# A change to a kernel

A Trainium2 kernel in raw Bass. Each change is traced through the code before it is run; then its result is given, and at the end why.

## The inputs

From the reference program:

~~~python
kernel_name = 'mk_adaln_d1_jaxref_r8_610ca8'
~~~

The reference program's inputs, by name, type and shape:

~~~text
L0_attn_hidden_states: float32 [1, 1024, 512]
L0_attn_scales_q: float32 [4, 4096]
L0_attn_scales_k: float32 [4, 1024]
L0_attn_scales_v: float32 [4, 1024]
L0_attn_scales_o: float32 [32, 512]
L0_attn_qw_q: int32 [512, 4096]
L0_attn_qw_k: int32 [512, 1024]
L0_attn_qw_v: int32 [512, 1024]
L0_attn_qw_o: int32 [4096, 512]
L0_ffn_W_gate: float16 [1792, 512]
L0_ffn_W_up: float16 [1792, 512]
L0_ffn_W_down: float16 [512, 1792]
L0_c: float32 [1, 512]
L0_wmod: float32 [512, 3072]
~~~

## The kernel

This version passes the check below. Parts that the changes do not touch are left out, as marked.

~~~python
from contextlib import ExitStack
from concourse import mybir
ALU = mybir.AluOpType
ACT = mybir.ActivationFunctionType
AX = mybir.AxisListType
F32 = mybir.dt.float32
F32R = mybir.dt.float32r
BF16 = mybir.dt.bfloat16
F16 = mybir.dt.float16
I32 = mybir.dt.int32
P = 128
S, H = 1024, 512
NH, NKV, HD = 32, 8, 128
HPG = NH // NKV
M = 1792
KT = H // P
ST = S // P
QB = 512
NB = S // QB
TPB = QB // P
# ... lines 21 to 23 left out
JWK, JWV, JWQ, JWO = 0, 1, 2, 2 + HPG
SCALE = float(HD) ** -0.5
EPS = 1e-5
# ... lines 27 to 29 left out
def f32(ap):
    return ap.bitcast(F32)
class Allocator:
    def __init__(self, nc, ctx):
        self.nc, self.ctx = nc, ctx
    def sbuf(self, name, shape, dt=F32):
        return self.ctx.enter_context(self.nc.sbuf_tensor(name, shape, dt))
# ... lines 37 to 40 left out
    def psum(self, name, shape, dt=F32):
        return self.ctx.enter_context(self.nc.psum_tensor(name, shape, dt))
    def sem(self, name):
        return self.ctx.enter_context(self.nc.semaphore(name))
class Normalise:
    def __init__(self, al, tag, x, xn, z, shift, scale1, ident, hT_hi, hT_lo):
        self.x, self.xn, self.z, self.shift, self.scale1 = x, xn, z, shift, scale1
        self.ident, self.hT_hi, self.hT_lo = ident, hT_hi, hT_lo
# ... lines 49 to 52 left out
    def use(self, banks, columns=None):
        self.banks = banks
        if columns is not None:
            self.stats, self.mv, self.var, self.std, self.rstd, self.fix = columns
    def tokens_dve(self, dve, b):
        x, mv, var, std, rstd, fix = self.x, self.mv, self.var, self.std, self.rstd, self.fix
        tiles, half = range(b * TPB, (b + 1) * TPB), slice(b * TPB, (b + 1) * TPB)
        for i in tiles:
            dve.bn_stats(self.stats[:, i, :], x[:, i, :]).then_inc(self.stats_done, 1)
        for i in tiles:
            dve.wait_ge(self.stats_done, i + 1)
            dve.bn_aggr(mv[:, i, :], self.stats[:, i, :]).then_inc(self.aggr_done, 1)
        dve.wait_ge(self.aggr_done, (b + 1) * TPB)
        dve.tensor_scalar(var[:, half], mv[:, half, 1], EPS, None, ALU.add).then_inc(self.var_done, 1)
        step = 5 * b
        dve.wait_ge(self.std_done, b + 1)
        dve.reciprocal(rstd[:, half], std[:, half]).then_inc(self.rstd_done, 1)
        dve.wait_ge(self.rstd_done, step + 1)
        dve.tensor_tensor(fix[:, half], rstd[:, half], rstd[:, half], ALU.mult).then_inc(self.rstd_done, 1)
        dve.wait_ge(self.rstd_done, step + 2)
        dve.tensor_tensor(fix[:, half], fix[:, half], var[:, half], ALU.mult).then_inc(self.rstd_done, 1)
        dve.wait_ge(self.rstd_done, step + 3)
        dve.tensor_scalar(fix[:, half], fix[:, half], -0.5, 1.5, ALU.mult, ALU.add).then_inc(self.rstd_done, 1)
        dve.wait_ge(self.rstd_done, step + 4)
        dve.tensor_tensor(rstd[:, half], rstd[:, half], fix[:, half], ALU.mult).then_inc(self.rstd_done, 1)
        dve.wait_ge(self.rstd_done, step + 5)
        for i in tiles:
            dve.tensor_scalar(self.xn[:, i, :], x[:, i, :], mv[:, i, 0:1], rstd[:, i:i + 1],
                              ALU.subtract, ALU.mult).then_inc(self.xn_done, 1)
    def root_act(self, act, b):
        half = slice(b * TPB, (b + 1) * TPB)
        act.wait_ge(self.var_done, b + 1)
        act.activation(self.std[:, half], self.var[:, half], ACT.Sqrt).then_inc(self.std_done, 1)
    def piece_pe(self, pe, n):
        b, kt = n // KT, n % KT
        if kt == 0:
            pe.wait_ge(self.xn_done, (b + 1) * TPB)
        banks = len(self.banks)
        if n >= banks:
            pe.wait_ge(self.modulated, n - banks + 1)
        for t in range(TPB):
            mm = pe.transpose(self.banks[n % banks][:, t * P:(t + 1) * P],
                              self.xn[:, b * TPB + t, kt * P:(kt + 1) * P], self.ident[:, :])
        mm.then_inc(self.turned, 1)
    def piece_act(self, act, n):
        b, kt = n // KT, n % KT
        act.wait_ge(self.turned, n + 1)
        if n >= 2:
            act.wait_ge(self.lo_done, n - 1)
        act.activation(self.z[:, n % 2, :], self.banks[n % len(self.banks)], ACT.Identity,
                       bias=self.shift[:, kt:kt + 1], scale=self.scale1[:, kt:kt + 1]).then_inc(self.modulated, 1)
        act.wait_ge(self.modulated, n + 1)
        act.copy(self.hT_hi[:, kt, b * QB:(b + 1) * QB], self.z[:, n % 2, :]).then_inc(self.hi_done, 1)
    def piece_lo(self, eng, n):
        b, kt = n // KT, n % KT
        c = slice(b * QB, (b + 1) * QB)
        eng.wait_ge(self.hi_done, n + 1)
        eng.tensor_tensor(self.hT_lo[:, kt, c], self.z[:, n % 2, :], f32(self.hT_hi[:, kt, c]),
                          ALU.subtract).then_inc(self.lo_done, 1)
def chunks_of(n):
    b, t = n // (HPG * TPB), n % TPB
    first = n if b == 0 else HPG * TPB + 2 * (n - HPG * TPB)
    width = b * TPB + t + 1
    return [(first + k, TPB * k, min(TPB, width - TPB * k)) for k in range(b + 1)]
# ... lines 117 to 125 left out
def attention_phase(nc, hT_hi, hT_lo, acc, ident, masks, kT_hi, kT_lo, pT_hi, pT_lo, x, z2, norm2, gates, mod_cols, raw,
# ... lines 127 to 130 left out
    with ctx:
        al = Allocator(nc, ctx)
        sbuf, psum, sem = al.sbuf, al.psum, al.sem
        cosT, sinT = sbuf("cosT", [P, S]), sbuf("sinT", [P, S])
        v_hi, v_lo = sbuf("v_hi", [P, ST, HD], F32R), sbuf("v_lo", [P, ST, HD], F32R)
        kv_parts = [al.sbuf_shared(n, [P, KT, HD], [P, H]) for n in ("wk_hi", "wk_lo", "wv_hi", "wv_lo")]
        q_parts = [[al.sbuf_shared(f"wq_{n}{h}", [P, KT, HD], [P, H]) for n in ("hi", "lo")] for h in range(HPG)]
        (wk_hi, wk_lo, wv_hi, wv_lo), kv_places = [x[0] for x in kv_parts], [x[1] for x in kv_parts]
        wq_hi, wq_lo = [x[0][0] for x in q_parts], [x[1][0] for x in q_parts]
# ... lines 140 to 144 left out
        qT_hi, qT_lo = sbuf("qT_hi", [P, 2, QB], F32R), sbuf("qT_lo", [P, 2, QB], F32R)
        swapped, roped = sbuf("swapped", [P, QB]), sbuf("roped", [P, QB])
        cosed, sined = gates[:, 0, :], gates[:, 1, :]
        probs = sbuf("probs", [P, 2, S])
        vT = probs[:, 0, :]
        roped_k = sbuf("roped_k", [P, NB, QB])
        (ctx_hi, w_shift), (ctx_lo, w_scale1) = (al.sbuf_shared(n, [P, HPG, QB]) for n in ("ctx_hi", "ctx_lo"))
        ctx_full = sbuf("ctx_full", [P, QB])
        r_spread = z2
        neg_max = sbuf("neg_max", [P, 2])
        mod_sign, mod_mag = sbuf("mod_sign", [P, 2 * KT]), sbuf("mod_mag", [P, 2 * KT])
        row_sum = sbuf("row_sum", [P, 2, TPB])
        row_recip = sbuf("row_recip", [P, 2, TPB])
        ps = psum("ps", [P, 8, 512])
# ... lines 159 to 182 stand in the diff
        gate_ready, gate_copied = sem("gate_ready"), sem("gate_copied")
        residual_scaled = [sem("residual_scaled_pool"), sem("residual_scaled_dve")]
        residual_added = [sem(f"residual_added{b}") for b in range(NB)]
        tables_loaded = sem("tables_loaded")
        w_loaded = [sem("w_loaded0"), sem("w_loaded1")]
        w_dequant, w_hi_done, w_lo_done = sem("w_dequant"), sem("w_hi_done"), sem("w_lo_done")
        k_proj, k_swapped, k_cos, k_sin, k_roped, k_hi_done, k_lo_done = (
            sem(n) for n in ("k_proj", "k_swapped", "k_cos", "k_sin", "k_roped", "k_hi_done", "k_lo_done"))
        v_proj, v_copied, v_turned, v_hi_done, v_lo_done = (
            sem(n) for n in ("v_proj", "v_copied", "v_turned", "v_hi_done", "v_lo_done"))
        q_proj, q_swapped, q_cos, q_sin, q_roped, q_hi_done, q_lo_done = (
            sem(n) for n in ("q_proj", "q_swapped", "q_cos", "q_sin", "q_roped", "q_hi_done", "q_lo_done"))
        scores_ready, min_ready, probs_ready = sem("scores_ready"), sem("min_ready"), sem("probs_ready")
        turn_ready, turn_hi, turn_lo = sem("turn_ready"), sem("turn_hi"), sem("turn_lo")
        recip_ready, r_turned, r_copied = sem("recip_ready"), sem("r_turned"), sem("r_copied")
        ctx_ready, ctx_scaled, ctx_hi_done, ctx_lo_done = (
            sem(n) for n in ("ctx_ready", "ctx_scaled", "ctx_hi_done", "ctx_lo_done"))
        out_ready, out_added = sem("out_ready"), sem("out_added")
# ... lines 201 to 209 left out
        def jobs_in(g, u, last):
            before = sum(len(x) for x in JOBS_IN[:u])
            jobs = []
            for i, k in enumerate(JOBS_IN[u]):
# ... lines 214 to 220 left out
        def out_tile(g, u, t, first):
            if u == 0:
                return None if first else (1, t, g * ST - TPB + t, CTX)
            if (u - OUT_AT, t) in OUT_SLOTS:
                i = OUT_SLOTS.index((u - OUT_AT, t))
                return 0, i, g * ST + i, PROJ
# ... lines 227 to 237 left out
        def w_parts(k):
            if k == JWK:
                hi, lo = wk_hi, wk_lo
            elif k == JWV:
                hi, lo = wv_hi, wv_lo
            elif k < JWO:
                hi, lo = wq_hi[k - JWQ], wq_lo[k - JWQ]
            else:
                return wo_hi[k - JWO][:, :], wo_lo[k - JWO][:, :]
            return hi[:, :, :].rearrange("p t n -> p (t n)"), lo[:, :, :].rearrange("p t n -> p (t n)")
# ... lines 248 to 253 left out
        def wait_bank(eng, g, kind, number):
            at = USES.index((kind, number))
            if at < 2 and g == 0:
                return
            before, k = USES[at - 2]
            gb = g if at >= 2 else g - 1
            if before == "T":
                eng.wait_ge(turn_lo, gb * CHUNKS + k + 1)
            else:
                eng.wait_ge(r_copied, gb * UNITS + k + 1)
        def chunk(bank, nj):
            return TURN[bank][:, 0:nj * P].rearrange("p (j q) -> p j q", q=P)
# ... lines 266 to 271 stand in the diff
            eng.wait_ge(scaled, count)
            eng.tensor_tensor(acc[:, i, :], acc[:, i, :], x[:, i, :], ALU.add).then_inc(done, 1)
        @block.sync
        def _(sp):
            def load_job(g, k, slot):
                sp.dma_start(w_int[:, slot, :], wjobs[g, k]).then_inc(w_loaded[slot], 16)
                sp.dma_start(w_scale[:, slot, :], sjobs[g, k].partition_broadcast(P)).then_inc(w_loaded[slot], 16)
            def load_x(b, loaded):
                sp.dma_start(x[:, b * TPB:(b + 1) * TPB, :],
                             x_dram[b * QB:(b + 1) * QB, :].rearrange("(t p) n -> p t n", p=P)).then_inc(loaded[b], 16)
            def load_mod2(j):
                col, places, _ = MOD2[j]
                for kt in range(KT):
                    sp.dma_start(places[kt][:, :], wmod_dram[kt * P:(kt + 1) * P, col * H:(col + 1) * H])\
# ... lines 286 to 294 stand in the diff
            load_x(1, x_loaded)
            for k in range(1, AHEAD):
                if k >= 2:
                    sp.wait_ge(w_dequant, k - 1)
                load_job(0, k, k % 2)
                if k == 1:
                    sp.dma_start(cosT[:, :], cos_dram).then_inc(tables_loaded, 16)
                    sp.dma_start(sinT[:, :], sin_dram).then_inc(tables_loaded, 16)
            for g, k, number, slot in all_jobs(0, False)[:2]:
                sp.wait_ge(w_dequant, number - 1)
                load_job(g, k, slot)
            def body(g, first, last):
# ... lines 307 to 309 left out
                for u in range(UNITS):
# ... lines 311 to 314 left out
                    if last and u in MOD2_LOAD:
                        j = MOD2_LOAD.index(u)
                        if j == 0:
                            sp.wait_ge(v_proj, NKV * NB)
                        elif j == 1:
                            sp.wait_ge(mod2_sums, KT)
                        else:
                            sp.wait_ge(q_proj, g * UNITS + HPG + 2 * (j - 1))
                        load_mod2(j)
                if last:
                    sp.wait_ge(ctx_ready, NKV * UNITS)
                    for b in range(NB):
# ... lines 327 to 332 left out
        def _(pool):
            pool.memset(ones[:, :], 1.0).then_inc(ones_ready, 1)
            def w_lo(number, k, slot):
                hi, lo = w_parts(k)
                pool.wait_ge(w_hi_done, number + 1)
                pool.tensor_tensor(lo, w_full[:, slot, :], f32(hi), ALU.subtract).then_inc(w_lo_done, 1)
            def q_add(unit):
                pool.wait_ge(q_sin, unit + 1)
                pool.tensor_tensor(roped[:, :], cosed, sined, ALU.add).then_inc(q_roped, 1)
            def ctx_lo_part(g, u):
# ... lines 343 to 354 stand in the diff
            pool.memset(f32(pT_lo[:, 7, 2 * P:3 * P]), 0.0).then_inc(ctx_lo_done, 1)
            for k in (4, 5):
                w_lo(k, k, k % 2)
            q_add(0)
            pool.memset(acc[:, :, :], 0.0).then_inc(out_added, 1)
            def body(g, first, last):
                for u in range(UNITS):
                    if not (last and u == UNITS - 1):
                        pool.wait_ge(q_lo_done, g * UNITS + u + 1)
                        q_add(g * UNITS + u + 1)
                    for w in range(UNITS):
                        if ctx_split_slot(w)[0] == u:
                            ctx_lo_part(g, w)
                    for _, k, number, slot in jobs_in(g, u, last):
                        w_lo(number, k, slot)
                ctx_lo_part(g, UNITS - 2)
                if last:
# ... lines 372 to 381 left out
                    pool.wait_ge(norm2.lo_done, 2)
                    for n in range(2, KT):
                        norm2.piece_lo(pool, n)
            over_groups(body)
        @block.scalar
        def _(act):
            def w_hi(number, k, slot):
                act.wait_ge(w_dequant, number + 1)
                act.copy(w_parts(k)[0], w_full[:, slot, :]).then_inc(w_hi_done, 1)
            def swap_halves(src):
                act.copy(swapped[0:64, :], src[64:128, :])
                return act.copy(swapped[64:128, :], src[0:64, :])
            def q_swap(unit, src):
                act.wait_ge(q_proj, unit + 1)
                swap_halves(src).then_inc(q_swapped, 1)
            def q_hi(unit, u):
                act.wait_ge(q_roped, unit + 1)
                act.copy(qT_hi[:, u % 2, :], roped[:, :]).then_inc(q_hi_done, 1)
            def turn(g, n):
                for c, j0, nj in chunks_of(n):
                    act.wait_ge(turn_ready, g * CHUNKS + c + 1)
                    act.copy(turned_parts(n, j0, nj)[0], chunk(bank_of("T", c), nj)).then_inc(turn_hi, 1)
            def r_copy(g, u):
# ... lines 405 to 407 left out
                act.copy(r_spread[:, u % 2, :], TURN[bank_of("R", u)]).then_inc(r_copied, 1)
            def ctx_hi_part(g, u):
# ... lines 410 to 412 left out
                act.copy(ctx_hi[:, u % HPG, :], ctx_full[:, :]).then_inc(ctx_hi_done, 1)
            def k_swap(g, half):
                act.wait_ge(k_proj, g * NB + half + 1)
                if half:
                    act.wait_ge(k_sin, g * NB + half)
                swap_halves(KEYS[half]).then_inc(k_swapped, 1)
            def k_hi(g, half):
                act.wait_ge(k_roped, g * NB + half + 1)
                act.copy(kT_hi[:, half * QB:(half + 1) * QB], roped_k[:, half, :]).then_inc(k_hi_done, 1)
            def v_copy(g, half):
                act.wait_ge(v_proj, g * NB + half + 1)
                act.copy(vT[:, half * QB:(half + 1) * QB], VALUES[half]).then_inc(v_copied, 1)
            def v_hi_part(g):
                act.wait_ge(v_turned, g + 1)
# ... lines 427 to 457 stand in the diff
                    width = (u // HPG * TPB + t + 1) * P
                    more = not (last and u == UNITS - 1)
                    if t == 0 and more:
                        q_swap(g * UNITS + u + 1, PROJ)
                    if n >= 2:
                        turn(g, n - 2)
                    if u and t == 2:
                        r_copy(g, u - 1)
                    act.wait_ge(min_ready, g * TILES + n + 1)
                    act.activation(probs[:, n % 2, 0:width], SCORES[n % 2][:, 0:width], ACT.Exp,
                                   bias=neg_max[:, n % 2:n % 2 + 1], scale=-1.0,
                                   accum_out=row_sum[:, u % 2, t:t + 1]).then_inc(probs_ready, 1)
                    if t == 1 and more:
                        q_hi(g * UNITS + u + 1, u + 1)
# ... lines 472 to 475 left out
                    if 2 <= t < 2 + len(jobs):
                        _, k, number, slot = jobs[t - 2]
                        w_hi(number, k, slot)
                ctx_hi_part(g, UNITS - 2)
                if not last:
                    k_swap(g + 1, 0)
                    k_swap(g + 1, 1)
                turn(g, TILES - 2)
                if not last:
                    k_hi(g + 1, 0)
                    v_copy(g + 1, 0)
                turn(g, TILES - 1)
                r_copy(g, UNITS - 1)
                if not last:
                    k_hi(g + 1, 1)
                    v_copy(g + 1, 1)
# ... lines 492 to 494 left out
                else:
                    for j in range(2):
                        act.wait_ge(gate_ready, j + 1)
                        act.copy(gates[:, j, :], GATE_ROWS[j]).then_inc(gate_copied, 1)
                    norm2.root_act(act, 0)
                    for n in range(KT):
                        norm2.piece_act(act, n)
# ... lines 502 to 504 left out
        def _(dve):
            def dequant(g, k, number, slot, count):
                dve.wait_ge(w_loaded[slot], count * 32)
                if not (isinstance(number, int) and number < 2):
                    dve.wait_ge(w_lo_done, number - 1)
                dve.scalar_tensor_tensor(out=w_full[:, slot, :], in0=w_int[:, slot, :], scalar=-ZERO,
                                         in1=w_scale[:, slot, :], op0=ALU.add, op1=ALU.mult).then_inc(w_dequant, 1)
            def q_rope(unit, u, src, first=False):
                c = slice(u // HPG * QB, (u // HPG + 1) * QB)
                dve.wait_ge(q_swapped, unit + 1)
                if not first:
                    dve.wait_ge(q_roped, unit)
                dve.scalar_tensor_tensor(out=cosed, in0=src, scalar=-SCALE, in1=cosT[:, c],
                                         op0=ALU.mult, op1=ALU.mult).then_inc(q_cos, 1)
                dve.scalar_tensor_tensor(out=sined, in0=swapped[:, :], scalar=-SCALE, in1=sinT[:, c],
                                         op0=ALU.mult, op1=ALU.mult).then_inc(q_sin, 1)
            def q_lo_part(unit, u):
                dve.wait_ge(q_hi_done, unit + 1)
                dve.tensor_tensor(qT_lo[:, u % 2, :], roped[:, :], f32(qT_hi[:, u % 2, :]),
                                  ALU.subtract).then_inc(q_lo_done, 1)
            def k_rope(g, half):
# ... lines 526 to 528 left out
                dve.tensor_tensor(roped_k[:, half, :], KEYS[half], cosT[:, c], ALU.mult).then_inc(k_cos, 1)
                if not isinstance(g, int) or g:
                    dve.wait_ge(q_roped, g * UNITS + 1)
                dve.tensor_tensor(sined, swapped[:, :], sinT[:, c], ALU.mult).then_inc(k_sin, 1)
                dve.wait_ge(k_cos, i)
                dve.wait_ge(k_sin, i)
                dve.tensor_tensor(roped_k[:, half, :], roped_k[:, half, :], sined, ALU.add).then_inc(k_roped, 1)
                dve.wait_ge(k_roped, i)
            def k_lo_part(g, half):
                c = slice(half * QB, (half + 1) * QB)
                dve.wait_ge(k_hi_done, g * NB + half + 1)
                dve.tensor_tensor(kT_lo[:, c], roped_k[:, half, :], f32(kT_hi[:, c]),
                                  ALU.subtract).then_inc(k_lo_done, 1)
            def v_lo_part(g):
                dve.wait_ge(v_hi_done, g + 1)
                dve.tensor_tensor(v_lo[:, :, :].rearrange("p t d -> p (t d)"), VTURN,
                                  f32(v_hi[:, :, :].rearrange("p t d -> p (t d)")), ALU.subtract).then_inc(v_lo_done, 1)
            def turn(g, n):
                for c, j0, nj in chunks_of(n):
                    hi, lo = turned_parts(n, j0, nj)
                    dve.wait_ge(turn_hi, g * CHUNKS + c + 1)
                    dve.tensor_tensor(lo, chunk(bank_of("T", c), nj), f32(hi), ALU.subtract).then_inc(turn_lo, 1)
            def recip(g, u):
# ... lines 552 to 554 left out
                dve.reciprocal(row_recip[:, u % 2, :], row_sum[:, u % 2, :]).then_inc(recip_ready, 1)
            def ctx_scale(g, u):
# ... lines 557 to 559 left out
                dve.tensor_tensor(ctx_full[:, :], CTX, r_spread[:, u % 2, :], ALU.mult).then_inc(ctx_scaled, 1)
            def out_add(number, tile, src):
                dve.wait_ge(out_ready, number + 1)
                dve.tensor_tensor(acc[:, tile, :], src, acc[:, tile, :], ALU.add).then_inc(out_added, 1)
            def weigh(rows, kt, total, sums, count):
                if kt == 0:
                    dve.tensor_scalar(total, rows, c_silu[:, kt:kt + 1], None, ALU.mult).then_inc(sums, 1)
                else:
                    dve.wait_ge(sums, count)
                    dve.scalar_tensor_tensor(out=total, in0=rows, scalar=c_silu[:, kt:kt + 1], in1=total,
                                             op0=ALU.mult, op1=ALU.add).then_inc(sums, 1)
            def mod2_sum(j, kt):
                _, places, total = MOD2[j]
                dve.wait_ge(mod2_loaded[j], 16 * KT)
                weigh(places[kt][:, :], kt, total, mod2_sums, j * KT + kt)
            def mod2_columns():
                gates, rest = slice(0, 2 * KT), slice(2 * KT, 3 * KT)
                dve.wait_ge(mod2_ready, 1)
                dve.tensor_scalar(mod_sign[:, :], PROJ[:, gates], 0.0, 2.0, ALU.is_ge, ALU.mult).then_inc(mod2_steps, 1)
                dve.tensor_scalar(mod_mag[:, :], PROJ[:, gates], -1.0, None, ALU.mult).then_inc(mod2_steps, 1)
                dve.tensor_copy(mod_cols[:, rest], PROJ[:, rest]).then_inc(mod2_steps, 1)
                dve.tensor_scalar(mod_cols[:, 3 * KT:4 * KT], PROJ[:, 3 * KT:4 * KT], 1.0, None,
                                  ALU.add).then_inc(mod2_steps, 1)
                dve.wait_ge(mod2_steps, 4)
                dve.tensor_tensor(mod_mag[:, :], mod_mag[:, :], PROJ[:, gates], ALU.max).then_inc(mod2_steps, 1)
                dve.wait_ge(mod2_steps, 5)
                dve.tensor_scalar(mod_mag[:, :], mod_mag[:, :], 0.25, None, ALU.max).then_inc(mod2_steps, 1)
# ... lines 587 to 623 stand in the diff
                    u, t = n // TPB, n % TPB
                    width = (u // HPG * TPB + t + 1) * P
                    more = not (last and u == UNITS - 1)
                    if t == 0 and u:
                        recip(g, u - 1)
                    dve.wait_ge(scores_ready, g * TILES + n + 1)
                    dve.tensor_reduce(neg_max[:, n % 2:n % 2 + 1], SCORES[n % 2][:, 0:width], AX.X,
                                      ALU.min).then_inc(min_ready, 1)
                    if pending is not None:
                        b, i, number, bank = pending
                        if first and number == 0:
                            dve.wait_ge(out_added, 1)
                        out_add(number, b * TPB + i, bank)
                    pending = out_tile(g, u, t, first)
                    if t == 0 and more:
                        q_rope(g * UNITS + u + 1, (u + 1) % UNITS, PROJ)
                    if t == 2 and more:
                        q_lo_part(g * UNITS + u + 1, u + 1)
                    jobs = jobs_in(g, u, last)
                    if 1 <= t < 1 + len(jobs):
                        gj, k, number, slot = jobs[t - 1]
                        before = sum(len(x) for x in JOBS_IN[:u]) + t - 1
                        dequant(gj, k, number, slot, AHEAD // 2 + g * (JOBS // 2) + before // 2 + 1)
# ... lines 647 to 666 left out
                dve.tensor_tensor(ctx_lo[:, HPG - 1, :], ctx_full[:, :], f32(ctx_hi[:, HPG - 1, :]),
                                  ALU.subtract).then_inc(ctx_lo_done, 1)
# ... lines 669 to 691 left out
        def _(pe):
            def projected(out, w_hi, w_lo, b, tiles=range(KT)):
                c = slice(b * QB, (b + 1) * QB)
                for kt in tiles:
                    pe.matmul(out, w_hi[:, kt, :], hT_hi[:, kt, c], start=(kt == 0), stop=False)
                    pe.matmul(out, w_hi[:, kt, :], hT_lo[:, kt, c], start=False, stop=False)
                    mm = pe.matmul(out, w_lo[:, kt, :], hT_hi[:, kt, c], start=False, stop=(kt == KT - 1))
                return mm
            def scores(g, n):
# ... lines 701 to 705 left out
                if n == 0:
                    pe.wait_ge(k_lo_done, (g + 1) * NB)
# ... lines 708 to 717 left out
            def turn(g, n):
                pe.wait_ge(probs_ready, g * TILES + n + 1)
                for c, j0, nj in chunks_of(n):
# ... lines 721 to 724 left out
                    for j in range(nj):
                        mm = pe.transpose(TURN[bank_of("T", c)][:, j * P:(j + 1) * P],
                                          probs[:, n % 2, (j0 + j) * P:(j0 + j + 1) * P], ident[:, :])
                    mm.then_inc(turn_ready, 1)
            def turn_recips(g, u):
                pe.wait_ge(recip_ready, g * UNITS + u + 1)
                wait_bank(pe, g, "R", u)
                for t in range(TPB):
                    mm = pe.transpose(TURN[bank_of("R", u)][:, t * P:(t + 1) * P],
                                      row_recip[:, u % 2, t:t + 1].to_broadcast([P, P]), ident[:, :])
                mm.then_inc(r_turned, 1)
            def times_v(g, u, side):
# ... lines 737 to 743 left out
                c = slice(side * 2 * P, (side + 1) * 2 * P)
                tiles = b * TPB + 2 * side + 2
                for j in range(tiles):
                    at = j + TPB * (1 - b)
                    pe.matmul(CTX[:, c], v_hi[:, j, :], pT_hi[:, at, c], start=(j == 0), stop=False)
                    pe.matmul(CTX[:, c], v_hi[:, j, :], pT_lo[:, at, c], start=False, stop=False)
                    mm = pe.matmul(CTX[:, c], v_lo[:, j, :], pT_hi[:, at, c], start=False, stop=(j == tiles - 1))
                if side == 1:
                    mm.then_inc(ctx_ready, 1)
            def project_out(tt, out):
                q = slice(tt * P, (tt + 1) * P)
                for h in range(HPG):
                    pe.matmul(out, ctx_hi[:, h, q], wo_hi[h][:, :], start=(h == 0), stop=False)
                    pe.matmul(out, ctx_hi[:, h, q], wo_lo[h][:, :], start=False, stop=False)
                    mm = pe.matmul(out, ctx_lo[:, h, q], wo_hi[h][:, :], start=False, stop=(h == HPG - 1))
                mm.then_inc(out_ready, 1)
            def keys(g):
                for half in range(NB):
                    projected(KEYS[half], wk_hi, wk_lo, half).then_inc(k_proj, 1)
            def values(g, half):
                if half == 0 and not (isinstance(g, int) and g == 0):
                    pe.wait_ge(probs_ready, g * TILES)
                projected(VALUES[half], wv_hi, wv_lo, half).then_inc(v_proj, 1)
            def turn_values(g):
                pe.wait_ge(v_copied, (g + 1) * NB)
                for j in range(ST):
                    mm = pe.transpose(VTURN[:, j * P:(j + 1) * P], vT[:, j * P:(j + 1) * P], ident[:, :])
                mm.then_inc(v_turned, 1)
            def mod_columns(out, sums, ready):
                for j, rows in enumerate(sums):
                    for kt in range(KT):
# ... lines 775 to 798 stand in the diff
            pe.wait_ge(w_lo_done, AHEAD)
            pe.wait_ge(ctx_lo_done, 1)
            scores(0, 0)
            def output(g, u, t, first):
                tile = out_tile(g, u, t, first)
                if tile is not None:
                    b, i, number, bank = tile
                    if i == 0:
                        pe.wait_ge(ctx_lo_done, 1 + (g * UNITS + HPG if b == 0 else g * UNITS))
# ... lines 808 to 812 left out
            def queries(g, u, t, last):
                quarters = q_quarters(u, t, last)
                if quarters:
                    w = (u + 2) % UNITS
                    if quarters[0] == 0:
# ... lines 818 to 821 left out
                        if u + 2 >= UNITS:
                            k = JWQ + w % HPG
                            number = [x[2] for x in all_jobs(g, last) if x[1] == k][0]
                            pe.wait_ge(w_lo_done, number + 1)
                    mm = projected(PROJ, wq_hi[w % HPG], wq_lo[w % HPG], w // HPG, quarters)
                    if quarters[-1] == KT - 1:
                        mm.then_inc(q_proj, 1)
            def body(g, first, last):
                for n in range(TILES):
# ... lines 831 to 840 left out
                    if u:
                        output(g, u, t, first)
# ... lines 843 to 863 left out
                else:
# ... lines 865 to 867 left out
                    for j in range(2):
                        for kt in range(KT):
                            col = mod_cols[:, j * KT + kt:j * KT + kt + 1]
                            mm = pe.matmul(GATE_ROWS[j][:, kt * P:(kt + 1) * P], col.to_broadcast([P, P]), ident[:, :],
# ... lines 872 to 880 left out
def ffn_phase(nc, hT_hi, hT_lo, x, norm2, gate, raw, loaded, ffn_dram, out_dram):
    ctx = ExitStack()
    with ctx:
        al = Allocator(nc, ctx)
        sbuf, psum, sem = al.sbuf, al.psum, (lambda n: al.sem("ffn_" + n))
# ... lines 886 to 891 left out
        ps = psum("ffn_ps", [P, 8, 512])
        gu_cast, down_cast, gate_up, silued, product, hi_done, lo_done, down = (
# ... lines 894 to 898 left out
        def over_steps(eng, body, first=0, after=None):
# ... lines 900 to 974 left out
        def _(pe):
            for n in range(KT, NB * KT):
                norm2.piece_pe(pe, n)
            def project(b, i, s):
# ... lines 979 to 985 left out
                for a in range(2):
                    for kt in range(KT):
                        pe.matmul(ps[:, 2 * s + a, :], w_gu[s][:, a * KT + kt, :], hT_hi[:, kt, c],
                                  start=(kt == 0), stop=False)
                        mm = pe.matmul(ps[:, 2 * s + a, :], w_gu[s][:, a * KT + kt, :], hT_lo[:, kt, c],
                                       start=False, stop=(kt == KT - 1))
                mm.then_inc(gate_up, 1)
            def project_down(m, s, first=False, last=False):
                pe.wait_ge(lo_done, m + 1)
                for t in range(TPB):
                    q = slice(t * P, (t + 1) * P)
                    pe.matmul(ps[:, 4 + t, :], mid_hi[s][:, q], w_down[s][:, :], start=first, stop=False)
                    mm = pe.matmul(ps[:, 4 + t, :], mid_lo[s][:, q], w_down[s][:, :], start=False, stop=last)
                mm.then_inc(down, 1)
            def body(b, i, s):
# ... lines 1001 to 1004 left out
                first = isinstance(i, int) and i == 0
# ... lines 1006 to 1013 left out
def build(nc, x, wmod, c, wjobs, sjobs, ffn, cos, sin, ident_dram, masks_dram, r_scratch, out):
    ctx = ExitStack()
    with ctx:
        al = Allocator(nc, ctx)
        hT_hi, hT_lo = al.sbuf("hT_hi", [P, KT, S], F32R), al.sbuf("hT_lo", [P, KT, S], F32R)
        acc = al.sbuf("acc", [P, ST, H])
        ident = al.sbuf("ident", [P, P])
        masks = al.sbuf("masks", [P, 2, P], BF16)
        mod_cols = al.sbuf("mod_cols", [P, 4 * KT])
        gates, z2 = al.sbuf("gates", [P, 2, H]), al.sbuf("z2", [P, 2, QB])
# ... lines 1024 to 1078 left out
~~~

## The check

Each version is built for the chip and then run in the instruction-level simulator with its race detector on. The run must end, and the outputs must be finite and agree with the reference within bounds. A version can fail by a data race, a semaphore race, a deadlock, NaN or inf, wrong values, a read of memory that it has not written, or a refusal by the build. The simulator fills memory that was never written with NaN and refuses most reads of bytes that still belong to an earlier tile.

## Change 1, to the kernel above

~~~diff
--- before.py
+++ after.py
@@ -159,24 +159,29 @@
         SCORES = [ps[:, 0:2, :].rearrange("p a n -> p (a n)"), ps[:, 2:4, :].rearrange("p a n -> p (a n)")]
         TURN, CTX, PROJ = [ps[:, 4, :], ps[:, 5, :]], ps[:, 6, :], ps[:, 7, :]
         xn = acc
-        z = probs[:, 0, :].rearrange("p (a n) -> p a n", n=QB)
         mod1_rows = probs[:, 1, :].rearrange("p (a n) -> p a n", n=H)
         c_col, c_silu, ones = sbuf("c_col", [P, KT]), sbuf("c_silu", [P, KT]), sbuf("ones", [P, 1])
         mod1 = sbuf("mod1", [P, 2 * KT])
         columns = [sbuf("ln_" + n, [P, ST, k] if k else [P, ST])
                    for n, k in (("stats", 6), ("mv", 2), ("var", 0), ("std", 0), ("rstd", 0), ("fix", 0))]
-        norm = Normalise(al, "n1_", x, xn, z, mod1[:, 0:KT], mod1[:, KT:2 * KT], ident, hT_hi, hT_lo)
-        norm.use(TURN, columns)
+        ln_stats, ln_mv, ln_var, ln_std, ln_rstd, ln_fix = columns
+        PIECES = [TURN[0], TURN[1], ps[:, 1, :], ps[:, 3, :]]
+        PIECE_Z = [probs[:, 0, 0:QB], probs[:, 0, QB:S], z2[:, 0, :], z2[:, 1, :]]
         norm2.use(TURN, columns)
         MOD2 = [(2, kv_places, roped_k[:, 0, :]),
                 (5, kv_places, roped_k[:, 1, :]),
                 (3, q_places[0], w_scale[:, 0, :]),
                 (4, q_places[1], w_scale[:, 1, :])]
         MOD2_LOAD, MOD2_SUM = (0, 3, 4, 5), (2, 4, 6, 7)
-        c_loaded, consts_loaded, wmod_loaded = sem("c_loaded"), sem("consts_loaded"), sem("wmod_loaded")
+        c_loaded, consts_loaded = sem("c_loaded"), sem("consts_loaded")
+        shift_loaded, scale_loaded = sem("shift_loaded"), sem("scale_loaded")
+        n1_stats, n1_aggr, n1_var, n1_std, n1_rstd, n1_xn, n1_turned = (
+            sem("n1_" + n) for n in ("stats", "aggr", "var", "std", "rstd", "xn", "turned"))
+        n1_z, n1_hi, n1_lo_even, n1_lo_odd = (sem("n1_" + n) for n in ("z", "hi", "lo_even", "lo_odd"))
+        scale_sums, shift_scaled = sem("scale_sums"), sem("shift_scaled")
         x_loaded = [sem(f"x_loaded{b}") for b in range(NB)]
         silu_done, ones_ready = sem("silu_done"), sem("ones_ready")
-        mod1_sums, mod1_ready, mod1_copied = sem("mod1_sums"), sem("mod1_ready"), sem("mod1_copied")
+        shift_sums, mod1_ready, mod1_copied = sem("shift_sums"), sem("mod1_ready"), sem("mod1_copied")
         mod2_loaded = [sem(f"mod2_loaded{j}") for j in range(len(MOD2))]
         mod2_sums, mod2_ready, mod2_steps = sem("mod2_sums"), sem("mod2_ready"), sem("mod2_steps")
         x_again = [sem(f"x_again{b}") for b in range(NB)]
@@ -266,6 +271,13 @@
         KEYS, VALUES = [ps[:, 0, :], ps[:, 1, :]], [ps[:, 2, :], ps[:, 3, :]]
         GATE_ROWS = [PROJ, TURN[1]]
         VTURN = ps[:, 4:6, :].rearrange("p a n -> p (a n)")
+        def piece_at(n):
+            return n % KT, slice(n // KT * QB, (n // KT + 1) * QB)
+        def piece_lo(eng, n, done):
+            kt, c = piece_at(n)
+            eng.wait_ge(n1_z, n + 1)
+            eng.wait_ge(n1_hi, n + 1)
+            eng.tensor_tensor(hT_lo[:, kt, c], PIECE_Z[n % KT], f32(hT_hi[:, kt, c]), ALU.subtract).then_inc(done, 1)
         def gate_tile(eng, i, scaled):
             eng.tensor_tensor(acc[:, i, :], acc[:, i, :], gates[:, 0, :], ALU.mult).then_inc(scaled, 1)
         def add_x(eng, i, scaled, count, done):
@@ -286,9 +298,9 @@
                         .then_inc(mod2_loaded[j], 16)
             sp.dma_start(c_col[:, :], c_dram).then_inc(c_loaded, 16)
             load_x(0, x_loaded)
-            for j, w in enumerate((w_shift, w_scale1)):
+            for j, (w, loaded) in enumerate(((w_shift, shift_loaded), (w_scale1, scale_loaded))):
                 sp.dma_start(w[:, :, :], wmod_dram[:, j * H:(j + 1) * H].rearrange("(t p) n -> p t n", p=P))\
-                    .then_inc(wmod_loaded, 16)
+                    .then_inc(loaded, 16)
             sp.dma_start(ident[:, :], ident_dram).then_inc(consts_loaded, 16)
             sp.dma_start(masks[:, :, :], masks_dram).then_inc(consts_loaded, 16)
             load_job(0, 0, 0)
@@ -343,12 +355,23 @@
                 pool.wait_ge(ctx_hi_done, g * UNITS + u + 1)
                 pool.tensor_tensor(ctx_lo[:, u % HPG, :], ctx_full[:, :], f32(ctx_hi[:, u % HPG, :]),
                                    ALU.subtract).then_inc(ctx_lo_done, 1)
+            for kt in range(1, KT):
+                if kt == 1:
+                    so_far = w_shift[:, 0, :]
+                else:
+                    so_far = mod1_rows[:, 0, :]
+                    pool.wait_ge(shift_sums, kt - 1)
+                pool.wait_ge(shift_scaled, kt + 1)
+                pool.tensor_tensor(mod1_rows[:, 0, :], so_far, w_shift[:, kt, :], ALU.add).then_inc(shift_sums, 1)
             w_lo(0, 0, 0)
-            for n in range(KT):
-                norm.piece_lo(pool, n)
-            for k in (1, 2, 3):
-                w_lo(k, k, k % 2)
-            pool.wait_ge(norm.lo_done, NB * KT)
+            piece_lo(pool, 0, n1_lo_even)
+            piece_lo(pool, 2, n1_lo_even)
+            w_lo(1, 1, 1)
+            w_lo(2, 2, 0)
+            piece_lo(pool, 4, n1_lo_even)
+            piece_lo(pool, 6, n1_lo_even)
+            w_lo(3, 3, 1)
+            pool.wait_ge(n1_lo_odd, KT)
             pool.memset(f32(pT_hi[:, 5, 0:P]), 0.0)
             pool.memset(f32(pT_lo[:, 5, 0:P]), 0.0)
             pool.memset(f32(pT_hi[:, 7, 2 * P:3 * P]), 0.0)
@@ -427,31 +450,44 @@
                 act.copy(v_hi[:, :, :].rearrange("p t d -> p (t d)"), VTURN).then_inc(v_hi_done, 1)
             act.wait_ge(c_loaded, 16)
             act.activation(c_silu[:, :], c_col[:, :], ACT.Silu).then_inc(silu_done, 1)
-            norm.root_act(act, 0)
+            def piece_hi(n):
+                kt, c = piece_at(n)
+                act.wait_ge(n1_turned, n + 1)
+                act.activation(hT_hi[:, kt, c], PIECES[n % KT], ACT.Identity, bias=mod1[:, kt:kt + 1],
+                               scale=mod1[:, KT + kt:KT + kt + 1]).then_inc(n1_hi, 1)
+            def root(b):
+                half = slice(b * TPB, (b + 1) * TPB)
+                act.wait_ge(n1_var, b + 1)
+                act.activation(ln_std[:, half], ln_var[:, half], ACT.Sqrt).then_inc(n1_std, 1)
+            root(0)
+            act.wait_ge(silu_done, 1)
+            act.wait_ge(shift_loaded, 16)
+            for kt in range(KT):
+                act.activation(w_shift[:, kt, :], w_shift[:, kt, :], ACT.Copy,
+                               scale=c_silu[:, kt:kt + 1]).then_inc(shift_scaled, 1)
             w_hi(0, 0, 0)
+            root(1)
             act.wait_ge(mod1_copied, 2)
             for n in range(KT):
-                if n == 2:
-                    norm.root_act(act, 1)
-                norm.piece_act(act, n)
+                piece_hi(n)
             w_hi(1, 1, 1)
-            norm.piece_act(act, KT)
-            norm.piece_act(act, KT + 1)
             w_hi(2, 2, 0)
-            norm.piece_act(act, KT + 2)
-            norm.piece_act(act, KT + 3)
+            for n in range(KT, NB * KT):
+                piece_hi(n)
+            k_swap(0, 0)
             w_hi(3, 3, 1)
-            k_swap(0, 0)
             k_hi(0, 0)
+            act.wait_ge(n1_lo_even, KT)
+            act.wait_ge(n1_lo_odd, KT)
+            v_copy(0, 0)
+            q_swap(0, CTX)
+            w_hi(4, 4, 0)
+            q_hi(0, 0)
             k_swap(0, 1)
-            w_hi(4, 4, 0)
+            w_hi(5, 5, 1)
             k_hi(0, 1)
-            w_hi(5, 5, 1)
-            v_copy(0, 0)
             v_copy(0, 1)
-            q_swap(0, CTX)
             v_hi_part(0)
-            q_hi(0, 0)
             def body(g, first, last):
                 for n in range(TILES):
                     u, t = n // TPB, n % TPB
@@ -587,37 +623,81 @@
                 dve.wait_ge(mod2_steps, 6)
                 dve.scalar_tensor_tensor(out=mod_cols[:, gates], in0=mod_sign[:, :], scalar=-1.0, in1=mod_mag[:, :],
                                          op0=ALU.add, op1=ALU.mult).then_inc(mod2_steps, 1)
-            dve.wait_ge(x_loaded[0], 16)
-            norm.tokens_dve(dve, 0)
+            def token_sums(b):
+                dve.wait_ge(x_loaded[b], 16)
+                for i in range(b * TPB, (b + 1) * TPB):
+                    dve.bn_stats(ln_stats[:, i, :], x[:, i, :]).then_inc(n1_stats, 1)
+                for i in range(b * TPB, (b + 1) * TPB):
+                    dve.wait_ge(n1_stats, i + 1)
+                    dve.bn_aggr(ln_mv[:, i, :], ln_stats[:, i, :]).then_inc(n1_aggr, 1)
+                half = slice(b * TPB, (b + 1) * TPB)
+                dve.wait_ge(n1_aggr, (b + 1) * TPB)
+                dve.tensor_scalar(ln_var[:, half], ln_mv[:, half, 1], EPS, None, ALU.add).then_inc(n1_var, 1)
+            def tokens(b):
+                half, step = slice(b * TPB, (b + 1) * TPB), 5 * b
+                rstd, fix, var = ln_rstd[:, half], ln_fix[:, half], ln_var[:, half]
+                dve.wait_ge(n1_std, b + 1)
+                dve.reciprocal(rstd, ln_std[:, half]).then_inc(n1_rstd, 1)
+                dve.wait_ge(n1_rstd, step + 1)
+                dve.tensor_tensor(fix, rstd, rstd, ALU.mult).then_inc(n1_rstd, 1)
+                dve.wait_ge(n1_rstd, step + 2)
+                dve.tensor_tensor(fix, fix, var, ALU.mult).then_inc(n1_rstd, 1)
+                dve.wait_ge(n1_rstd, step + 3)
+                dve.tensor_scalar(fix, fix, -0.5, 1.5, ALU.mult, ALU.add).then_inc(n1_rstd, 1)
+                dve.wait_ge(n1_rstd, step + 4)
+                dve.tensor_tensor(rstd, rstd, fix, ALU.mult).then_inc(n1_rstd, 1)
+                dve.wait_ge(n1_rstd, step + 5)
+                for i in range(b * TPB, (b + 1) * TPB):
+                    dve.tensor_scalar(xn[:, i, :], x[:, i, :], ln_mv[:, i, 0:1], ln_rstd[:, i:i + 1],
+                                      ALU.subtract, ALU.mult).then_inc(n1_xn, 1)
+            def piece_z(n):
+                kt = n % KT
+                dve.wait_ge(n1_turned, n + 1)
+                if n >= KT:
+                    if n % 2:
+                        dve.wait_ge(n1_lo_odd, (n - KT) // 2 + 1)
+                    else:
+                        dve.wait_ge(n1_lo_even, (n - KT) // 2 + 1)
+                dve.tensor_scalar(PIECE_Z[n % KT], PIECES[n % KT], mod1[:, KT + kt:KT + kt + 1], mod1[:, kt:kt + 1],
+                                  ALU.mult, ALU.add).then_inc(n1_z, 1)
+            token_sums(0)
+            tokens(0)
+            dve.wait_ge(silu_done, 1)
+            dve.wait_ge(scale_loaded, 16)
+            for kt in range(KT):
+                weigh(w_scale1[:, kt, :], kt, mod1_rows[:, 1, :], scale_sums, kt)
             dequant(0, 0, 0, 0, 1)
-            dve.wait_ge(silu_done, 1)
-            dve.wait_ge(wmod_loaded, 32)
-            for kt in range(KT):
-                for j, w in enumerate((w_shift, w_scale1)):
-                    weigh(w[:, kt, :], kt, mod1_rows[:, j, :], mod1_sums, 2 * kt + j - 1)
-            dve.wait_ge(mod1_ready, 1)
+            token_sums(1)
+            dve.wait_ge(mod1_ready, 2)
             dve.tensor_copy(mod1[:, 0:KT], CTX[:, 0:KT]).then_inc(mod1_copied, 1)
             dve.tensor_scalar(mod1[:, KT:2 * KT], CTX[:, KT:2 * KT], 1.0, None, ALU.add).then_inc(mod1_copied, 1)
-            dve.wait_ge(x_loaded[1], 16)
-            norm.tokens_dve(dve, 1)
+            dve.wait_ge(mod1_copied, 2)
+            piece_z(0)
+            piece_z(1)
+            piece_z(2)
+            piece_lo(dve, 1, n1_lo_odd)
+            piece_z(3)
+            piece_lo(dve, 3, n1_lo_odd)
             dequant(0, 1, 1, 1, 1)
-            dve.wait_ge(norm.lo_done, KT)
-            norm.piece_lo(dve, KT)
+            tokens(1)
             dequant(0, 2, 2, 0, 2)
-            norm.piece_lo(dve, KT + 1)
-            norm.piece_lo(dve, KT + 2)
+            dve.wait_ge(tables_loaded, 32)
+            for n in (KT, KT + 1):
+                piece_z(n)
+            piece_lo(dve, KT + 1, n1_lo_odd)
+            for n in (KT + 2, KT + 3):
+                piece_z(n)
+            piece_lo(dve, KT + 3, n1_lo_odd)
             dequant(0, 3, 3, 1, 2)
-            norm.piece_lo(dve, KT + 3)
-            dve.wait_ge(tables_loaded, 32)
             k_rope(0, 0)
             k_lo_part(0, 0)
             dequant(0, 4, 4, 0, 3)
+            q_rope(0, 0, CTX, first=True)
+            q_lo_part(0, 0)
+            dequant(0, 5, 5, 1, 3)
             k_rope(0, 1)
             k_lo_part(0, 1)
-            dequant(0, 5, 5, 1, 3)
-            q_rope(0, 0, CTX, first=True)
             v_lo_part(0)
-            q_lo_part(0, 0)
             def body(g, first, last):
                 pending = None
                 for n in range(TILES):
@@ -775,24 +855,45 @@
                         mm = pe.matmul(out[:, j * KT + kt:j * KT + kt + 1], rows[:, kt * P:(kt + 1) * P], ones[:, :],
                                        start=True, stop=True)
                 mm.then_inc(ready, 1)
+            def pieces(b):
+                pe.wait_ge(n1_xn, (b + 1) * TPB)
+                for n in range(b * KT, (b + 1) * KT):
+                    kt = n % KT
+                    if b:
+                        pe.wait_ge(n1_hi, n - KT + 1)
+                        pe.wait_ge(n1_z, n - KT + 1)
+                    for t in range(TPB):
+                        mm = pe.transpose(PIECES[kt][:, t * P:(t + 1) * P], xn[:, b * TPB + t, kt * P:(kt + 1) * P],
+                                          ident[:, :])
+                    mm.then_inc(n1_turned, 1)
+            def wait_piece(n):
+                if n % 2:
+                    pe.wait_ge(n1_lo_odd, n // 2 + 1)
+                else:
+                    pe.wait_ge(n1_lo_even, n // 2 + 1)
+            pe.wait_ge(consts_loaded, 32)
+            pieces(0)
             pe.wait_ge(ones_ready, 1)
-            pe.wait_ge(mod1_sums, 2 * KT)
-            mod_columns(CTX, [mod1_rows[:, j, :] for j in range(2)], mod1_ready)
-            pe.wait_ge(consts_loaded, 32)
-            for n in range(KT + 2):
-                norm.piece_pe(pe, n)
+            pe.wait_ge(shift_sums, KT - 1)
+            mod_columns(CTX[:, 0:KT], [mod1_rows[:, 0, :]], mod1_ready)
+            pe.wait_ge(scale_sums, KT)
+            mod_columns(CTX[:, KT:2 * KT], [mod1_rows[:, 1, :]], mod1_ready)
             pe.wait_ge(w_lo_done, 1)
-            pe.wait_ge(norm.lo_done, KT)
-            projected(KEYS[0], wk_hi, wk_lo, 0).then_inc(k_proj, 1)
-            for n in range(KT + 2, NB * KT):
-                norm.piece_pe(pe, n)
-            pe.wait_ge(norm.lo_done, NB * KT)
-            projected(KEYS[1], wk_hi, wk_lo, 1).then_inc(k_proj, 1)
+            for kt in range(KT):
+                wait_piece(kt)
+                mm = projected(KEYS[0], wk_hi, wk_lo, 0, [kt])
+            mm.then_inc(k_proj, 1)
+            pieces(1)
             pe.wait_ge(w_lo_done, 2)
             values(0, 0)
+            pe.wait_ge(w_lo_done, 3)
+            pe.wait_ge(mod1_copied, 2)
+            projected(CTX, wq_hi[0], wq_lo[0], 0).then_inc(q_proj, 1)
+            for kt in range(KT):
+                wait_piece(KT + kt)
+                mm = projected(KEYS[1], wk_hi, wk_lo, 1, [kt])
+            mm.then_inc(k_proj, 1)
             values(0, 1)
-            pe.wait_ge(w_lo_done, 3)
-            projected(CTX, wq_hi[0], wq_lo[0], 0).then_inc(q_proj, 1)
             pe.wait_ge(w_lo_done, 4)
             projected(PROJ, wq_hi[1], wq_lo[1], 0).then_inc(q_proj, 1)
             turn_values(0)
~~~

### Trace

1. The diff, hunk by hunk.
- Setup: the first `norm` goes. `PIECES` become banks 4, 5, 1, 3. `PIECE_Z` becomes two halves of `probs[:, 0]` plus `z2`. New `n1_*`, `shift_*` and `scale_*` semaphores appear.
- Helpers: `piece_at` and `piece_lo(eng, n, done)`.
- Sync: `wmod_loaded` is split into `shift_loaded` and `scale_loaded`.
- Pool: adds the shift rows into `mod1_rows[:, 0, :]`, then interleaves `w_lo` 0 to 3 with even `piece_lo`.
- Activation queue: scales `w_shift` in place, runs `piece_hi`, and reorders `k_swap`, `w_hi`, `q_swap`, `q_hi`, `v_copy`.
- Vector queue: `token_sums`, `tokens`, `piece_z`, odd `piece_lo`; `q_rope`, `q_lo_part` and `dequant(0, 5, ...)` move before `k_rope(0, 1)`.
- TensorE: `pieces`, `wait_piece`; KEYS and the first query projection are reordered.

2. Setup and sync. Does every new buffer have a writer before its first read? `w_shift` gets one DMA (`shift_loaded` 16) and `w_scale1` another (`scale_loaded` 16). The scalar queue waits `act.wait_ge(shift_loaded, 16)` and `silu_done` 1; the vector queue waits `scale_loaded` 16 and `silu_done` 1. Each increment is one whole DMA, so 16 means landed.

3. Pool shift sums. For kt = 1, `shift_scaled` 2 covers rows 0 and 1. For kt = 2 it waits `shift_sums` 1 and `shift_scaled` 3; for kt = 3, 2 and 4. The final value is 3 = KT - 1, which TensorE awaits. All operands are SBUF, legal for GpSimd. `mod1_rows[:, 0, :]` lies in `probs[:, 1]`, apart from `PIECE_Z` in `probs[:, 0]`.

4. First half. TensorE runs `pieces(0)` after `n1_xn` 4 and fills banks 4, 5, 1, 3. It then makes both column groups in `CTX`, giving `mod1_ready` 2. The vector queue reaches that wait after `dequant(0, 0, ...)` and `token_sums(1)`. The scalar queue's `w_hi(0)` and `root(1)` need only `w_dequant` 1 and `n1_var` 2. No cycle here.

5. `piece_hi(n)` and `piece_z(n)` both start from `n1_turned` n + 1 and read the same bank. Is anything ordering them? No line does; for n = 0 both begin after `mod1_copied` 2 and read bank 4. The Trainium skill's PSUM page says that ScalarE and VectorE reads of one bank and quadrant collide on the chip, reads against reads included. Two reads are no data conflict in bytes; whether the check counts them is not shown, so this stays a possible conflict.

6. Z slots. `piece_z(4)` waits `n1_lo_even` 1, `piece_z(5)` `n1_lo_odd` 1, `piece_z(6)` even 2, `piece_z(7)` odd 2. These match the counts after `piece_lo` of 0, 1, 2, 3. Each semaphore has one incrementing engine. Reuse is ordered.

7. Bank reuse on TensorE. `pieces(1)` waits `n1_hi` and `n1_z` n - KT + 1, so each bank is free of its first piece. `KEYS[1]` is bank 1, which holds piece 6. Does its first matmul wait for piece 6 to be read? It is preceded by `wait_piece(4)`, that is `n1_lo_even` 3. That follows Pool's `piece_lo` 4, which waits `n1_z` 5 and `n1_hi` 5. Piece 6 is finished only at `n1_z` 7 and `n1_hi` 7. The earlier `w_lo_done` 3 comes from `w_lo(2)`, before `piece_lo` 4 on Pool. So the start of `KEYS[1]` is not ordered after the readers of piece 6. The query projection into `CTX` sits in between, so on a likely schedule those reads have ended; the ordering is nevertheless missing. `values(0, 1)` into bank 3 follows `wait_piece(7)` and is covered.

8. Reordered tail. Run the queues after piece 7.
- Scalar: `k_swap(0, 0)`, `w_hi(3)`, `k_hi(0, 0)`, lo waits, `v_copy(0, 0)`, `q_swap(0, CTX)`, `w_hi(4, 4, 0)`, `q_hi(0, 0)`, `k_swap(0, 1)`, `w_hi(5, 5, 1)`.
- Vector: `dequant` 3, `k_rope(0, 0)`, `k_lo_part(0, 0)`, `dequant` 4, `q_rope(0, ...)`, `q_lo_part(0, 0)`, `dequant` 5.
- Pool, after `w_lo(3, 3, 1)` and the memsets, unchanged: `for k in (4, 5): w_lo(k, k, k % 2)`, then `q_add(0)`.

9. Who raises `q_roped` for `q_hi(0, 0)`? It waits `act.wait_ge(q_roped, unit + 1)`, value 1. The printed increment is in Pool's `q_add`: `.then_inc(q_roped, 1)`. Pool must first pass `w_lo(5, 5, 1)`, whose line is `pool.wait_ge(w_hi_done, number + 1)`, value 6.

10. Can `w_hi_done` reach 6? Values 1 to 5 come from `w_hi` 0 to 4. The sixth is `w_hi(5, 5, 1)`, on the scalar queue behind `q_hi(0, 0)`. So the scalar queue waits for Pool's `q_add(0)`, and Pool waits for the scalar queue's `w_hi(5)`. A queue issues its waits in order, so neither proceeds.

11. Could another queue break it? The vector queue makes it tighter: `dequant(0, 5, 5, 1, 3)` stands behind `q_lo_part(0, 0)`, which waits `q_hi_done` 1, itself from the blocked `q_hi`. The old order put `w_hi(5, ...)` before `q_hi(0, 0)` and `dequant` 5 before `q_rope`, so the Pool order then worked. The cycle needs no timing.

12. Other tail buffers, briefly. `swapped` is reused by `q_swap` after `k_hi(0, 0)` has seen `k_roped` 1, and by `k_swap(0, 1)` after `q_hi`. `sined` is rewritten by `k_rope(0, 1)` after `q_lo_part`, which implies `q_roped` 1. These would be ordered if reached.

13. Weighing. The shared-bank reads (step 5) and the unwaited start of `KEYS[1]` (step 7) come earlier in time, but the first depends on what the check counts and the second on the schedule. The `q_hi(0, 0)` / `w_lo(5)` cycle holds on every schedule. The forecast is a hang in the prologue, with a race on bank 1 as the alternative.

Verdict before the run: it deadlocks (chance of passing: 2 in 100).

### Result

The version failed with a data race.

~~~text
PsumBankConflict: PSUM bank conflict (core 0): DVE READ(ps) and the earlier Activation READ(ps) both use PSUM bank 4, partitions 0-31, and nothing orders them: the earlier instruction is Activation instruction #9 and engine DVE is only synchronized with Activation instructions through #6.
Prior Instruction I-854 : ACT Activation wait:S[n1_turned]>=1 out=[dt.float32r@hT_hi_set:[[4096, 128], [1, 512]]] in=[dt.float32@ps_set+2048:[[4096, 128], [1, 512]], dt.float32@mod1_set:[[8, 128], [1, 1]], dt.float32@mod1_set+4:[[8, 128], [1, 1]], 0] func=ActivationFunctionType.Identity  update:S[n1_hi]++1
Current Instruction I-3180 : DVE TensorScalarPtr wait:S[n1_turned]>=1 out=[dt.float32@probs_set:[[2048, 128], [1, 512]]] in=[dt.float32@ps_set+2048:[[4096, 128], [1, 512]], dt.float32@mod1_set+4:[[8, 128], [1, 1]], dt.float32@mod1_set:[[8, 128], [1, 1]]] op0=AluOpType.mult reverse0=False op1=AluOpType.add reverse1=False apply_transpose=False is_tensor_scalar_addr=False is_scalar_tensor_tensor=False is_tensor_tensor_scan=False negate_second_output=False  update:S[n1_z]++1
~~~

## Trying a fix

Step 5 found it: Activation #9 is `piece_hi(0)`, the DVE read `piece_z(0)`, both on bank 4; DVE's clock stops at #6, the last `shift_scaled` copy. `piece_z` must wait for `n1_hi`. Steps 7 and 10 hold too; bank 1 and Pool's order need mending.

~~~diff
--- before.py
+++ after.py
@@ -377,7 +377,7 @@
             pool.memset(f32(pT_hi[:, 7, 2 * P:3 * P]), 0.0)
             pool.memset(f32(pT_lo[:, 7, 2 * P:3 * P]), 0.0).then_inc(ctx_lo_done, 1)
-            for k in (4, 5):
-                w_lo(k, k, k % 2)
+            w_lo(4, 4, 0)
             q_add(0)
+            w_lo(5, 5, 1)
             pool.memset(acc[:, :, :], 0.0).then_inc(out_added, 1)
             def body(g, first, last):
@@ -653,5 +653,5 @@
             def piece_z(n):
                 kt = n % KT
-                dve.wait_ge(n1_turned, n + 1)
+                dve.wait_ge(n1_hi, n + 1)
                 if n >= KT:
                     if n % 2:
@@ -890,4 +890,5 @@
             pe.wait_ge(mod1_copied, 2)
             projected(CTX, wq_hi[0], wq_lo[0], 0).then_inc(q_proj, 1)
+            pe.wait_ge(n1_z, NB * KT - 1)
             for kt in range(KT):
                 wait_piece(KT + kt)
~~~

`n1_hi` n + 1 already implies `n1_turned` n + 1, so each bank is read by ACT, then DVE. `n1_z` 7 frees bank 1 before `KEYS[1]`. Pool's `q_add(0)` now needs only `w_hi_done` 5 and `q_sin` 1, both raised before `q_hi(0, 0)`, so the cycle opens. No new wait points back along a queue. The remaining risk is a left-out wait that relied on the old tail order, such as `v_lo_part` before `q_lo_part`. Chance of passing: 80 in 100.

The patched version passed the check.

The pass confirms that the patched version is free of what the check looks for; it was not run on a chip. The patch cures the fault and gives up the overlap of the two reads of a bank. The bank 1 and Pool hunks were not tested alone. "`piece_z` must wait for `n1_hi`": `piece_hi` waiting for `n1_z` would order them too. "needs only": Pool also waits for `n1_lo_odd` 4 before `q_add(0)`.

## Why change 1 failed

Two engines may not touch one PSUM bank and quadrant unordered, reads included: the rule comes from the message and the Trainium skill's PSUM page. Before the change only the scalar queue read the piece's bank, in `piece_act`; `piece_lo` took `z` from SBUF.

A run on a chip can go wrong if the reads overlap: that page measured ScalarE-read with VectorE-read raising `PSUM_COLLISION` and returning wrong data.

The trace in hindsight. Step 5 found the very pair, n = 0 on bank 4, then left it open as a possible conflict: "whether the check counts them is not shown". The check as printed does not name bank conflicts, so the doubt itself was fair. But the page the step cited lists read against read as a collision and asks for a guard by bank, and the message shows that the check counts it.

Step 13 then ranked it below the hang. The missing order holds on every schedule, since no wait links the two reads, and step 13 itself placed the pair earlier in time. The order missing in step 7 does not depend on the schedule either, as step 13 has it; only whether the bytes go wrong does. Its alternative, "a race on bank 1", was step 7's finding and not this pair on bank 4.

The other two findings stand on the code, though no run shows either. Step 7's unwaited `KEYS[1]` is gone from the patched version, where `n1_z` 7 comes first. The cycle of steps 9 to 11 is gone too: with `q_add(0)` between `w_lo(4, 4, 0)` and `w_lo(5, 5, 1)`, `q_roped` 1 no longer needs `w_hi_done` 6.

To carry over. When a change makes two of TensorE, ScalarE and VectorE touch one PSUM bank in the same quadrant, look for waits that order the two accesses, directly or through other queues, even if both only read. A semaphore from a shared producer does not order its two consumers. With no such order it is a bank conflict, and it is met before a deadlock further down the queues.
